# A change to a kernel

A Trainium2 kernel in raw Bass for eight cores. Each change is traced through the code before it is run; then its result is given, and at the end why.

## The inputs

The reference program's inputs, by name, type and shape, before any split over the cores:

~~~text
L0_attn_hidden_states: float32 [8, 512, 128]
L0_attn_Wq: float32 [128, 128]
L0_attn_bq: float32 [128]
L0_attn_Wk: float32 [128, 128]
L0_attn_bk: float32 [128]
L0_attn_Wv: float32 [128, 128]
L0_attn_bv: float32 [128]
L0_attn_Wo: float32 [128, 128]
L0_attn_bo: float32 [128]
L0_attn_dist_emb: float32 [73, 8]
L0_ffn_Win: float32 [128, 64]
L0_ffn_bin_: float32 [64]
L0_ffn_W1: float32 [64, 16]
L0_ffn_b1: float32 [64, 16]
L0_ffn_W2: float32 [64, 16]
L0_ffn_b2: float32 [64]
L0_ffn_Wout: float32 [64, 128]
L0_ffn_bout: float32 [128]
~~~

## The kernel

This version passes the check below. Lines that stand in the diff are not repeated here, as marked.

~~~python
from contextlib import ExitStack
import numpy as np
import concourse.bass as bass
from concourse import mybir
from concourse.bass_utils import run_bass_kernel_spmd
F32 = mybir.dt.float32
F16 = mybir.dt.float16
ALU = mybir.AluOpType
ACT = mybir.ActivationFunctionType
AX_X = mybir.AxisListType.X
NCORES = 8
L, H = 512, 128
NH, D = 16, 8
LEFT, RIGHT = 64, 8
NPOS = LEFT + RIGHT + 1
M, INNER = 64, 16
P = 128
LT = L // P
LN_EPS = 1e-5
SCALE = float(D) ** -0.5
VW = 16
GQ = 16
NPAIR = L // GQ
HG = NH // 2
CH = 64
NCH = L // CH
GC = CH // GQ
BQ = 32
NEXP = NCH * LT
# ... lines 30 to 37 stand in the diff
KW = KL + L
KT0 = RTILE - RBEG
TW = KW - KT0
TL = L - RTILE
YOFF = P + LEFT - J
YL = YOFF + P
YROFF = -J
# ... lines 45 to 58 stand in the diff
AHEAD = 8
ROW, SUMS, TURN, OUT = range(4)
def events():
    ev = [(GC * c + GC - 1 if c in (0, NCH - 1) else GC * c + GC, ROW, c) for c in range(NCH)]
    for lt in range(LT):
        done = AHEAD + 2 * LT * lt + 2 * LT + 1
        ev += [(done + 1, SUMS, lt), (done + 2, TURN, lt), (done + 3, OUT, lt)]
    return sorted(ev)
EVENTS = events()
NSTEP = EVENTS[-1][0] + 1
def ring_slots():
    pair, event, n = {}, {}, 0
    for k in range(NSTEP):
        if k < NPAIR:
            pair[k] = n
            n += 2
        for step, what, i in EVENTS:
            if step == k:
                event[what, i] = n
                n += 1
    return pair, event
PAIR_SLOT, EVENT_SLOT = ring_slots()
def in_band(rt, first, n):
    lt = first // P
    if rt == lt:
        return True
    if rt < lt:
# ... lines 86 to 94 stand in the diff
        def pb(name, shape):
            return ctx.enter_context(nc.psum_tensor(name, shape, F32))
        def sem(name):
            return ctx.enter_context(nc.semaphore(name))
        base = sb("base", [P, LT, H])
        ew = sb("ew", [P, E_END])
# ... lines 101 to 107 stand in the diff
        std = sb("std", [P, LT])
        tmp = sb("tmp", [P, 3, LT])
        rstd = sb("rstd", [P, LT])
# ... lines 111 to 118 stand in the diff
        kl = sb("kl", [P, TW], F16)
        bqc = sb("bqc", [P, NH, NBLK], F16)
# ... lines 121 to 129 stand in the diff
        rden = sb("rden", [P, NH])
        onorm = sb("onorm", [P, NH, D])
        oT = sb("oT", [P, P])
        mcol = sb("mcol", [P, NCH, 2, GC])
        mrow = sb("mrow", [2 * GC, 2, P], F16)
        rows = sb("rows", [P, H])
        s_in = sb("s_in", [P, L // 2])
        relu = sb("relu", [P, INNER, L // 2])
        gT = sb("gT", [P, L // 2])
        ps_a = pb("ps_a", [P, NA, L])
        ps_b = pb("ps_b", [P, 4, L])
        ps_o = pb("ps_o", [P, L])
        ident = ew[:, E_ID:E_ID + P]
# ... lines 143 to 154 stand in the diff
        a_full, a_free, b_full, e_done = sem("a_full"), sem("a_free"), sem("b_full"), sem("e_done")
        p_done, o_free, s_rec = sem("p_done"), sem("o_free"), sem("s_rec")
        r_full, g_mul, g_add, d_out = sem("r_full"), sem("g_mul"), sem("g_add"), sem("d_out")
# ... lines 158 to 195 stand in the diff
                    sp.wait_ge(a_free, EVENT_SLOT[OUT, n] + 1)
                    sp.dma_start(out[n * P:(n + 1) * P], base[:, n]).then_inc(d_out, 16)
# ... lines 198 to 240 stand in the diff
                    nc.gpsimd.tensor_tensor(relu[:, n - 8:n], relu[:, n - 8:n], w2[:, n - 8:n], ALU.mult).then_inc(g_mul, 1)
                pool.wait_ge(g_mul, 2)
                for i in range(NADD):
                    n = INNER >> i + 1
                    if i:
                        pool.wait_ge(g_add, i)
                    nc.gpsimd.tensor_tensor(relu[:, 0:n], relu[:, 0:n], relu[:, n:2 * n], ALU.add).then_inc(g_add, 1)
                pool.wait_ge(g_add, NADD)
                nc.gpsimd.tensor_scalar(gT[:], relu[:, 0], 1.0, col(COL_B2), ALU.mult, ALU.add).then_inc(g_add, 1)
                pool.wait_ge(c_xn, LT)
                pool.wait_ge(c_rows, 1)
                nc.gpsimd.tensor_tensor(base[:], base[:], rows[:].unsqueeze(1).broadcast_to([P, LT, H]), ALU.add).then_inc(c_base, 1)
            @block.tensor
            def _(pe):
                def max_pair(p):
                    n = PAIR_SLOT[p]
# ... lines 257 to 263 stand in the diff
                        if k1 > k0:
                            for s, bank in order:
                                rows64 = slice(64 * s, 64 * s + 64)
                                w = bd[rows64].rearrange("p b h j u -> p (b h j) u")[:, :, p]
                                nc.tensor.matmul(ps_a[:, bank, k0:k1], w, kh[rows64, off + k0:off + k1], start=(k0 == 0), stop=True,
                                                 skip_group_check=True, tile_position=(64 * s, 0))
                    for s, bank in order[::-1]:
                        for b in range(GQ // J):
# ... lines 272 to 281 stand in the diff
                    k0 = RTILE * (rt - 1) if rt > lt else TL + P * rt
                    y0 = YL + P * rt + YROFF if rt > lt else P * rt + YOFF
                    if i >= 2:
# ... lines 285 to 302 stand in the diff
                        pe.wait_ge(o_free, lt)
                    pe.wait_ge(e_done, LT * (2 * lt + 1) + rt + 1)
                    for h in range(NH):
                        m = nc.tensor.matmul(ps_o[32 * (h % 4):32 * (h % 4) + VW, h // 4 * P:(h // 4 + 1) * P], vrow[:, rt, h],
                                             prob[:, lt % 2, rt, :, h], start=(rt == 0 and h < 4), stop=(rt == LT - 1),
                                             skip_group_check=True, tile_position=(0, 32 * (h % 4)))
                    m.then_inc(p_done, 1)
                def event(what, i):
                    n = EVENT_SLOT[what, i]
                    ps = ps_a[:, n % NA]
                    if n >= NA:
                        pe.wait_ge(a_free, n + 1 - NA)
                    if what == ROW:
                        pe.wait_ge(a_free, PAIR_SLOT[GC * i + GC - 1] + 2)
                        m = nc.tensor.transpose(ps[0:2 * GC, 0:P], mcol[:, i].rearrange("p s g -> p (s g)"), ident)
                    if what == SUMS:
                        pe.wait_ge(o_free, i + 1)
                        for qd in range(4):
                            m = nc.tensor.transpose(ps[:, qd * P:(qd + 1) * P], osb[:, qd * P:(qd + 1) * P], ident)
                    if what == TURN:
                        pe.wait_ge(a_free, EVENT_SLOT[SUMS, i] + 1)
                        m = nc.tensor.transpose(ps[:, 0:P], onorm[:].rearrange("p h d -> p (h d)"), ident)
                    if what == OUT:
                        pe.wait_ge(a_free, EVENT_SLOT[TURN, i] + 1)
                        pe.wait_ge(g_add, NADD + 1)
                        nc.tensor.matmul(ps[:, 0:P], oT[:], lw[:, L_WO:L_WO + H], start=True, stop=False)
                        o = L_WOUT + i // 2 * H
                        m = nc.tensor.matmul(ps[:, 0:P], gT[:, i % 2 * P:(i % 2 + 1) * P], lw[:, o:o + H], start=False, stop=True)
                    m.then_inc(a_full, 1)
                pe.wait_ge(d_early, 16)
                for n in range(LT):
                    pe.wait_ge(c_xn, n + 1)
                    nc.tensor.transpose(ps_b[:, n, 0:P], xn[:, n], ident).then_inc(t_full, 1)
# ... lines 336 to 376 stand in the diff
                        values(i // (2 * LT), i % (2 * LT))
                    for step, what, i in EVENTS:
                        if step == k and what != ROW:
                            event(what, i)
            @block.vector
            def _(dve):
                def event(what, i):
                    n = EVENT_SLOT[what, i]
                    ps = ps_a[:, n % NA]
                    dve.wait_ge(a_full, n + 1)
                    if what == ROW:
                        if i >= 2:
                            dve.wait_ge(d_m[i % 2], 16 * GC * (i // 2))
                        nc.vector.tensor_copy(mrow[:, i % 2].rearrange("u (h b j) -> u h b j", h=HG, j=J),
                                              ps[0:2 * GC, 0:P].rearrange("u (b h j) -> u h b j", h=HG, j=J)).then_inc(a_free, 1)
                    if what == SUMS:
                        sums = ps.rearrange("p (h i) -> p h i", h=NH)
                        nc.vector.reciprocal(rden[:], sums[:, :, D]).then_inc(s_rec, 1)
# ... lines 395 to 409 stand in the diff
                for n in range(LT):
                    m = nc.vector.bn_stats(stats[:, n], base[:, n])
                m.then_inc(c_stats, 1)
                dve.wait_ge(c_stats, 1)
                for n in range(LT):
                    m = nc.vector.bn_aggr(mv[:, n], stats[:, n])
                m.then_inc(c_stats, 1)
                dve.wait_ge(c_stats, 2)
                nc.vector.tensor_scalar(var[:], mv[:, :, 1], LN_EPS, None, ALU.add).then_inc(c_var, 1)
                dve.wait_ge(c_var, 2)
                nc.vector.reciprocal(tmp[:, 0], std[:]).then_inc(c_rstd, 1)
                dve.wait_ge(c_rstd, 1)
                nc.vector.scalar_tensor_tensor(out=tmp[:, 1], in0=tmp[:, 0], scalar=-0.5, in1=tmp[:, 0], op0=ALU.mult, op1=ALU.mult).then_inc(c_rstd, 1)
                dve.wait_ge(c_rstd, 2)
                nc.vector.tensor_tensor(tmp[:, 2], tmp[:, 1], var[:], ALU.mult).then_inc(c_rstd, 1)
                dve.wait_ge(c_rstd, 3)
                nc.vector.scalar_tensor_tensor(out=rstd[:], in0=tmp[:, 2], scalar=1.5, in1=tmp[:, 0], op0=ALU.add, op1=ALU.mult).then_inc(c_rstd, 1)
                dve.wait_ge(c_rstd, 4)
                for n in range(LT):
                    nc.vector.tensor_scalar(xn[:, n], base[:, n], mv[:, n, 0:1], rstd[:, n:n + 1], ALU.subtract, ALU.mult).then_inc(c_xn, 1)
                for n in (1, 3):
# ... lines 431 to 461 stand in the diff
                        for i, s in enumerate((1, 0)):
                            dve.wait_ge(a_full, n + i + 1)
                            nc.vector.tensor_reduce(mcol[:, k // GC, s, k % GC:k % GC + 1], ps_a[:, (n + i) % NA], AX_X, ALU.max,
                                                    negate=True).then_inc(a_free, 1)
                    for step, what, i in EVENTS:
                        if step == k:
                            event(what, i)
            @block.scalar
            def _(act):
                act.dma_start(ew[:], early).then_inc(d_early, 16)
                act.wait_ge(d_early, 16)
                nc.scalar.activation(warm[:, 0:1], ew[:, E_ID:E_ID + 1], ACT.Sqrt)
                act.wait_ge(c_var, 1)
                nc.scalar.activation(std[:], var[:], ACT.Sqrt).then_inc(c_var, 1)
# ... lines 476 to 504 stand in the diff
                act.wait_ge(d_late, 16)
                for k in range(INNER):
                    nc.scalar.activation(relu[:, k], s_in[:], ACT.Relu, bias=lw[:, L_B1 + k:L_B1 + k + 1],
                                         scale=lw[:, L_W1 + k:L_W1 + k + 1]).then_inc(r_full, 1)
                def take_sums(lt):
                    act.wait_ge(p_done, LT * (lt + 1))
                    if lt:
                        act.wait_ge(a_free, EVENT_SLOT[SUMS, lt - 1] + 1)
                    nc.scalar.copy(osb[:], ps_o[:]).then_inc(o_free, 1)
                for i in range(NEXP):
                    c, rt = i // LT, i % LT
                    lt = c * CH // P
                    act.wait_ge(b_full, i + 1)
# ... lines 518 to 525 stand in the diff
def lay_out(a):
    def f(name):
# ... lines 528 to 548 stand in the diff
    shapes = (("x", [L, H]), ("early", [P, E_END]), ("late", [P, L_END]), ("toep_raw", [P, YLEN]))
    ins = [nc.dram_tensor(n, s, F32, kind="ExternalInput").ap() for n, s in shapes]
    build(nc, *ins, nc.dram_tensor("out", [L, H], F32, kind="ExternalOutput").ap())
    return nc
def kernel(**inputs):
    hidden = np.asarray(inputs["L0_attn_hidden_states"])
    weights = lay_out(inputs)
    per_core = [{"x": np.ascontiguousarray(hidden[c]), **weights} for c in range(NCORES)]
    r = run_bass_kernel_spmd(build_program(), per_core, core_ids=list(range(NCORES)))
    return np.stack([r.results[c]["out"] for c in range(NCORES)])
~~~

## The check

Each version is built for the chip and then run in the instruction-level simulator with its race detector on. The run must end, and the outputs must be finite and agree with the reference within bounds. A version can fail by a data race, a semaphore race, a deadlock, NaN or inf, wrong values, a read of memory that it has not written, or a refusal by the build. The simulator fills memory that was never written with NaN and refuses most reads of bytes that still belong to an earlier tile.

## Change 1, to the kernel above

~~~diff
--- before.py
+++ after.py
@@ -30,8 +30,8 @@
 J = 4
 NBLK = L // J
 CB = CH // J
-ROWS = 3 * J * D
-U0 = 2 * J * D
+PARTS = 4
+MROW = 3 * 2 * D
 RBEG = GQ + RIGHT
 RTILE = P
 KR, KL = 0, L - RBEG
@@ -45,14 +45,15 @@
 YR = P + J
 YLEN = YL + YR
 E_WQ, E_WK, E_ID, E_COL = 0, H, 2 * H, 3 * H
-COL_BQ, COL_BK, COL_EL, COL_ER, COL_BIN, COL_B2 = range(6)
-NCOL = 6
+COL_BQ, COL_BK, COL_EL, COL_ER, COL_BIN, COL_B2, COL_BV = range(7)
+NCOL = 7
 E_M4 = E_COL + NCOL
 E_M8 = E_M4 + J
-E_END = E_M8 + HG
+E_TL, E_TR, E_LO, E_NLO = (E_M8 + HG + n for n in range(4))
+E_END = E_M8 + HG + 4
 L_WV, L_WO, L_WIN, L_WOUT = 0, H, 2 * H, 2 * H + M
 L_ROW = L_WOUT + 2 * H
-L_W1 = L_ROW + 3 * H
+L_W1 = L_ROW + 2 * H
 L_B1, L_W2 = L_W1 + INNER, L_W1 + 2 * INNER
 L_END = L_W1 + 3 * INNER
 NA = 3
@@ -86,9 +87,8 @@
         return rt * P + P - 1 > first - LEFT
     return rt * P < first + n - 1 + RIGHT
 def build(nc, x, early, late, toep_raw, out):
-    qj_d = [nc.dram_tensor(f"q_blocks_{n}", [J, D, NH, NBLK], F16, kind="Internal").ap() for n in ("hi", "lo")]
-    qn_d = [nc.dram_tensor(f"q_heads_{n}", [4, 4, D, L], F16, kind="Internal").ap() for n in ("hi", "lo")]
-    k_d = [nc.dram_tensor(f"keys_{n}", [4, 32, TW], F16, kind="Internal").ap() for n in ("hi", "lo")]
+    q_d = [nc.dram_tensor(f"q_heads_{n}", [2, 4, 2, D, L], F16, kind="Internal").ap() for n in ("hi", "lo")]
+    k_d = [nc.dram_tensor(f"keys_{n}", [2, 4, 2 * D, TW], F16, kind="Internal").ap() for n in ("hi", "lo")]
     with ExitStack() as ctx:
         def sb(name, shape, dt=F32):
             return ctx.enter_context(nc.sbuf_tensor(name, shape, dt))
@@ -101,7 +101,8 @@
         lw = sb("lw", [P, L_END])
         traw = sb("traw", [P, YLEN])
         toep = sb("toep", [P, YLEN], F16)
-        colc = sb("colc", [P, 3])
+        tlow = sb("tlow", [P, YLEN], F16)
+        colc = sb("colc", [P, 5])
         stats = sb("stats", [P, LT, 6])
         mv = sb("mv", [P, LT, 2])
         var = sb("var", [P, LT])
@@ -111,8 +112,6 @@
         warm = sb("warm", [P, 2])
         xn = sb("xn", [P, LT, H])
         xT = sb("xT", [P, L])
-        qjh = sb("qjh", [P, J, NBLK], F16)
-        qjl = sb("qjl", [P, J, NBLK], F16)
         qnh = sb("qnh", [P, L], F16)
         qnl = sb("qnl", [P, L], F16)
         kh = sb("kh", [P, KW], F16)
@@ -121,9 +120,11 @@
         bq3 = sb("bq3", [P, NBLK, NH, J], F16)
         m4h = sb("m4h", [P, J], F16)
         qbh = sb("qbh", [P, GQ // J, J, NPAIR], F16)
+        qbl = sb("qbl", [P, GQ // J, J, NPAIR], F16)
+        sel = sb("sel", [P, 2, NH, PARTS, D], F16)
         bd = sb("bd", [P, GQ // J, HG, J, NPAIR], F16)
         kst = sb("kst", [P, 4, TW], F16)
-        qbd = sb("qbd", [P, 4, 4, L], F16)
+        qbd = sb("qbd", [P, 4, 2, L], F16)
         vrow = sb("vrow", [P, LT, NH, VW])
         prob = sb("prob", [P, 2, LT, P // BQ, NH, BQ])
         osb = sb("osb", [P, L])
@@ -143,12 +144,13 @@
         def col(n):
             return ew[:, E_COL + n:E_COL + n + 1]
         d_x, d_early, d_late, d_toep = sem("d_x"), sem("d_early"), sem("d_late"), sem("d_toep")
-        d_bqc, d_kst, d_qbd = [sem(f"d_bqc{a}") for a in range(3)], sem("d_kst"), sem("d_qbd")
-        d_qj, d_qn, d_k = ([sem(f"{n}_{x}") for x in ("hi", "lo")] for n in ("d_qj", "d_qn", "d_k"))
+        d_kst, d_qbd = sem("d_kst"), sem("d_qbd")
+        d_q, d_k = ([sem(f"{n}_{x}") for x in ("hi", "lo")] for n in ("d_q", "d_k"))
         c_stats, c_var, c_rstd, c_col, c_xn = sem("c_stats"), sem("c_var"), sem("c_rstd"), sem("c_col"), sem("c_xn")
         t_full, c_xTa, c_xTd = sem("t_full"), sem("c_xTa"), sem("c_xTd")
-        q_full, k_full, v_full, s_full = sem("q_full"), sem("k_full"), sem("v_full"), sem("s_full")
-        c_qh, c_ql, c_kh, c_kl, c_toep, c_toepl = (sem(n) for n in ("c_qh", "c_ql", "c_kh", "c_kl", "c_toep", "c_toepl"))
+        q_full, k_full, v_full, s_full, b_sel = sem("q_full"), sem("k_full"), sem("v_full"), sem("s_full"), sem("b_sel")
+        c_qn, c_qnl, c_qbl, c_kh, c_kl, c_toep, c_toepl = (sem(n) for n in ("c_qn", "c_qnl", "c_qbl", "c_kh", "c_kl", "c_toep", "c_toepl"))
+        c_sel, c_bqc, h_turn = sem("c_sel"), sem("c_bqc"), sem("h_turn")
         c_v, c_s, c_base, c_rows, c_m4 = sem("c_v"), sem("c_s"), sem("c_base"), sem("c_rows"), sem("c_m4")
         c_qb, c_bd, c_qbd0, c_kst0, c_po = sem("c_qb"), sem("c_bd"), sem("c_qbd0"), sem("c_kst0"), sem("c_po")
         c_bq0, c_bqp = sem("c_bq0"), sem("c_bqp")
@@ -158,38 +160,35 @@
         d_m = [sem("d_m0"), sem("d_m1")]
         NQDMA = 12
         NADD = INNER.bit_length() - 1
-        def store_blocks(eng, x, src):
-            for j in range(J):
-                eng.dma_start(qj_d[x][j].rearrange("d h b -> h d b"), src[:, j]).then_inc(d_qj[x], 16)
-        def load_blocks(eng, a, x):
-            eng.dma_start(bqc[32 * a:32 * a + 32], qj_d[x].rearrange("j d h b -> (j d) h b")).then_inc(d_bqc[a], 16)
         def load_diagonal(eng, a, x):
-            for r in range(4):
-                row = 32 * a + 8 * r
-                eng.dma_start(qbd[row:row + D, :, r], qn_d[x][:, r].rearrange("s d q -> d s q")).then_inc(d_qbd, 16)
+            for g in range(2):
+                for r in range(2):
+                    row = 64 * g + 2 * D * a + D * r
+                    eng.dma_start(qbd[row:row + D, :, r], q_d[x][g, :, r].rearrange("s d q -> d s q")).then_inc(d_qbd, 16)
         def load_keys(eng, a, x):
-            eng.dma_start(kst[32 * a:32 * a + 32], k_d[x].rearrange("s r k -> r s k")).then_inc(d_kst, 16)
+            for g in range(2):
+                row = 64 * g + 2 * D * a
+                eng.dma_start(kst[row:row + 2 * D], k_d[x][g].rearrange("s r k -> r s k")).then_inc(d_kst, 16)
         with nc.Block() as block:
             @block.sync
             def _(sp):
                 sp.dma_start(base[:], x.rearrange("(t p) f -> p t f", p=P)).then_inc(d_x, 16)
                 sp.dma_start(traw[:], toep_raw).then_inc(d_toep, 16)
                 sp.dma_start(lw[:], late).then_inc(d_late, 16)
-                sp.wait_ge(c_qh, 1)
-                store_blocks(sp, 0, qjh)
-                sp.wait_ge(d_qj[0], 16 * J)
-                load_blocks(sp, 2, 0)
-                sp.wait_ge(c_ql, 1)
-                store_blocks(sp, 1, qjl)
-                load_blocks(sp, 0, 0)
-                sp.wait_ge(d_qj[1], 16 * J)
-                load_blocks(sp, 1, 1)
+                sp.wait_ge(c_qn, 1)
+                sp.dma_start(q_d[0].rearrange("g s r d q -> (g s r d) q"), qnh[:]).then_inc(d_q[0], 16)
+                sp.wait_ge(c_qnl, 1)
+                sp.dma_start(q_d[1].rearrange("g s r d q -> (g s r d) q"), qnl[:]).then_inc(d_q[1], 16)
+                sp.wait_ge(d_q[0], 16)
+                sp.wait_ge(c_qbd0, 1)
+                load_diagonal(sp, 0, 0)
+                load_diagonal(sp, 1, 0)
+                sp.wait_ge(d_q[1], 16)
+                load_diagonal(sp, 2, 1)
                 for c in range(NCH):
                     sp.wait_ge(a_free, EVENT_SLOT[ROW, c] + 1)
-                    if c == 0:
-                        sp.wait_ge(c_qbd0, 4)
                     for u in range(GC):
-                        dst = bass.AP(qbd, 96 * 16 * L + CH * c + GQ * u, [[16 * L, 1], [L, NH], [1, GQ]])
+                        dst = bass.AP(qbd, MROW * 8 * L + CH * c + GQ * u, [[64 * 8 * L, 2], [L, HG], [1, GQ]])
                         src = bass.AP(mrow, u * 2 * P + c % 2 * P, [[GC * 2 * P, 2], [GQ, HG], [1, GQ]])
                         sp.dma_start(dst, src).then_inc(d_m[c % 2], 16)
                 for n in range(LT):
@@ -198,43 +197,25 @@
                 sp.wait_ge(d_out, 16 * LT)
             @block.gpsimd
             def _(pool):
-                nc.gpsimd.memset(kst[96:P].rearrange("p s k -> p (s k)"), 1.0).then_inc(c_kst0, 1)
-                pool.wait_ge(c_kst0, 1)
-                for s in range(4):
-                    nc.gpsimd.memset(qbd[:, s].rearrange("p r q -> p (r q)").bitcast(F32), 0.0).then_inc(c_qbd0, 1)
+                ones = float(np.array([0x3C003C00], np.uint32).view(np.float32)[0])
+                nc.gpsimd.memset(kst[:].rearrange("p s k -> p (s k)").bitcast(F32), ones).then_inc(c_kst0, 1)
+                nc.gpsimd.memset(sel[:].rearrange("p x h a d -> p (x h a d)").bitcast(F32), 0.0).then_inc(c_sel, 1)
+                nc.gpsimd.memset(qbd[:].rearrange("p s r q -> p (s r q)").bitcast(F32), 0.0).then_inc(c_qbd0, 1)
                 pool.wait_ge(d_early, 16)
                 nc.gpsimd.tensor_copy(m4h[:], ew[:, E_M4:E_M4 + J]).then_inc(c_m4, 1)
+                pool.wait_ge(c_sel, 1)
+                for x, a in ((0, 0), (0, 1), (1, 2)):
+                    nc.gpsimd.tensor_copy(sel[:, x, :, a], ident.rearrange("p (h d) -> p h d", d=D)).then_inc(c_sel, 1)
                 pool.wait_ge(d_late, 16)
-                nc.gpsimd.tensor_tensor(rows[:], lw[:, L_ROW + H:L_ROW + 2 * H], lw[:, L_ROW + 2 * H:L_ROW + 3 * H], ALU.add).then_inc(c_rows, 1)
-                pool.wait_ge(c_qh, 2)
-                pool.dma_start(qn_d[0].rearrange("s r d q -> (s r d) q"), qnh[:]).then_inc(d_qn[0], 16)
-                pool.wait_ge(d_qn[0], 16)
-                pool.wait_ge(c_qbd0, 4)
-                load_diagonal(pool, 0, 0)
-                load_diagonal(pool, 1, 0)
-                pool.wait_ge(c_ql, 2)
-                pool.dma_start(qn_d[1].rearrange("s r d q -> (s r d) q"), qnl[:]).then_inc(d_qn[1], 16)
-                pool.wait_ge(d_qn[1], 16)
-                load_diagonal(pool, 2, 1)
+                nc.gpsimd.tensor_tensor(rows[:], lw[:, L_ROW:L_ROW + H], lw[:, L_ROW + H:L_ROW + 2 * H], ALU.add).then_inc(c_rows, 1)
                 pool.wait_ge(c_m4, 1)
-                def spread(first, r0, r1):
-                    b = slice(first, first + 8)
-                    shape = [r1 - r0, 8, NH, J]
-                    nc.gpsimd.tensor_tensor(bq3[r0:r1, b], bqc[r0:r1, :, b].rearrange("p h b -> p b h").unsqueeze(3).broadcast_to(shape),
-                                            m4h[r0:r1].unsqueeze(1).unsqueeze(1).broadcast_to(shape), ALU.mult).then_inc(c_bqp, 1)
-                for a in range(3):
-                    pool.wait_ge(d_bqc[a], 16)
-                pool.wait_ge(c_rows, 1)
-                for first in (CB, CB + 8):
-                    spread(first, 0, ROWS)
-                pool.wait_ge(c_bqp, 2)
-                for first in (0, 8):
-                    spread(first, 0, U0)
-                pool.wait_ge(c_bqp, 4)
-                for c in range(2, NCH):
-                    for first in (CB * c, CB * c + 8):
-                        spread(first, 0, ROWS)
-                pool.wait_ge(c_bqp, 2 * NCH)
+                pool.wait_ge(c_bqc, 4)
+                for n in range(1, NCH):
+                    for first in (CB * n, CB * n + 8):
+                        b = slice(first, first + 8)
+                        shape = [P, 8, NH, J]
+                        nc.gpsimd.tensor_tensor(bq3[:, b], bqc[:, :, b].rearrange("p h b -> p b h").unsqueeze(3).broadcast_to(shape),
+                                                m4h[:].unsqueeze(1).unsqueeze(1).broadcast_to(shape), ALU.mult).then_inc(c_bqp, 1)
                 w2 = lw[:, L_W2:L_W2 + INNER].unsqueeze(2).broadcast_to([P, INNER, L // 2])
                 for i, n in enumerate((8, INNER)):
                     pool.wait_ge(r_full, n)
@@ -257,7 +238,7 @@
                     if n + 1 >= NA:
                         pe.wait_ge(a_free, n + 2 - NA)
                     if p % GC == 0 and p > 0:
-                        pe.wait_ge(c_bqp, 2 if p == GC else 4 + 2 * (p // GC - 1))
+                        pe.wait_ge(c_bqp, 2 * (p // GC))
                     c1 = min(L, GQ * p + RBEG)
                     order = ((0, (n + 1) % NA), (1, n % NA))
                     for k0, k1, off in ((0, c1, KL), (c1, L, KR - RBEG)):
@@ -272,10 +253,11 @@
                             q0 = GQ * p + J * b
                             k0 = max(0, q0 - LEFT)
                             y = k0 - q0 + YOFF
-                            m = nc.tensor.matmul(ps_a[32 * b:32 * b + 32, bank, k0:c1], bq3[U0:ROWS, q0 // J, HG * s:HG * s + HG].rearrange("p h j -> p (h j)"),
-                                                 toep[U0:ROWS, y:y + c1 - k0], start=False, stop=True, skip_group_check=True,
-                                                 tile_position=(U0, 32 * b))
+                            m = nc.tensor.matmul(ps_a[32 * b:32 * b + 32, bank, k0:c1], bq3[:, q0 // J, HG * s:HG * s + HG].rearrange("p h j -> p (h j)"),
+                                                 toep[:, y:y + c1 - k0], start=False, stop=True, skip_group_check=True,
+                                                 tile_position=(0, 32 * b))
                         m.then_inc(a_full, 1)
+                n_turn = [0]
                 def exp_unit(i):
                     c, rt = i // LT, i % LT
                     lt = c * CH // P
@@ -285,18 +267,33 @@
                         pe.wait_ge(e_done, i - 1)
                     if rt == 0:
                         pe.wait_ge(d_m[c % 2], 16 * GC * (c // 2 + 1))
-                    banks = [ps_b[:, 2 * (i % 2) + n].rearrange("p (h q) -> p h q", q=BQ) for n in range(2)]
-                    for s in range(4):
-                        for n in range(2):
-                            q0 = CH * c + BQ * n
-                            m = nc.tensor.matmul(banks[n][:, 4 * s:4 * s + 4], kst[:, s, k0:k0 + P], qbd[:, s, :, q0:q0 + BQ],
-                                                 start=(s == 0), stop=True, skip_group_check=True)
-                    for n in range(2):
-                        for b in range(BQ // J):
-                            q0 = CH * c + BQ * n + J * b
-                            if in_band(rt, q0, J):
-                                m = nc.tensor.matmul(banks[n][:, :, J * b:J * b + J], toep[0:ROWS, y0 - q0:y0 - q0 + P],
-                                                     bq3[0:ROWS, q0 // J], start=False, stop=True, skip_group_check=True)
+                    q0, bank = CH * c, 2 * (i % 2)
+                    blocks = [q for q in range(q0, q0 + CH, J) if in_band(rt, q, J)]
+                    if not blocks:
+                        for s in range(4):
+                            for g in range(2):
+                                rows64 = slice(64 * g, 64 * g + 64)
+                                m = nc.tensor.matmul(ps_b[:, bank + g, 2 * CH * s:2 * CH * (s + 1)].rearrange("p (r q) -> p r q", r=2),
+                                                     kst[rows64, s, k0:k0 + P], qbd[rows64, s, :, q0:q0 + CH],
+                                                     start=(s == 0), stop=True, skip_group_check=True, tile_position=(64 * g, 0))
+                    else:
+                        banks = [ps_b[:, bank + n].rearrange("p (h q) -> p h q", q=BQ) for n in range(2)]
+                        n_turn[0] += 1
+                        for turn in range(2):
+                            if turn:
+                                pe.wait_ge(h_turn, n_turn[0])
+                            for s in range(4):
+                                for g in range(2):
+                                    n = (g + turn) % 2
+                                    rows64, h = slice(64 * g, 64 * g + 64), 8 * g + 2 * s
+                                    m = nc.tensor.matmul(banks[n][:, h:h + 2], kst[rows64, s, k0:k0 + P], qbd[rows64, s, :, q0 + BQ * n:q0 + BQ * (n + 1)],
+                                                         start=(turn == 0 and s == 0), stop=True, skip_group_check=True, tile_position=(64 * g, 0))
+                            if not turn:
+                                m.then_inc(h_turn, 1)
+                            for q in blocks[turn * len(blocks) // 2:(turn + 1) * len(blocks) // 2]:
+                                n, at = (q - q0) // BQ, q % BQ
+                                m = nc.tensor.matmul(banks[n][:, :, at:at + J], toep[:, y0 - q:y0 - q + P], bq3[:, q // J],
+                                                     start=False, stop=True, skip_group_check=True)
                     m.then_inc(b_full, 1)
                 def values(lt, rt):
                     if rt == 0 and lt:
@@ -336,41 +333,55 @@
                 pe.wait_ge(c_xTa, 2)
                 pe.wait_ge(c_xTd, 2)
                 nc.tensor.matmul(ps_a[:, 0], ew[:, E_WQ:E_WQ + H], xT[:], start=True, stop=True).then_inc(q_full, 1)
-                nc.tensor.matmul(ps_a[:, 1], ew[:, E_WK:E_WK + H], xT[:], start=True, stop=True).then_inc(k_full, 1)
+                nc.tensor.matmul(ps_a[:, 2], ew[:, E_WK:E_WK + H], xT[:], start=True, stop=True).then_inc(k_full, 1)
+                pe.wait_ge(c_sel, 4)
+                for x in range(2):
+                    if x:
+                        pe.wait_ge(c_qbl, 1)
+                    else:
+                        pe.wait_ge(c_qb, 1)
+                    for h in range(NH):
+                        for j in range(J):
+                            o = h % 4 * NBLK
+                            m = nc.tensor.matmul(ps_b[32 * j:32 * j + 32, h // 4, o:o + NBLK].rearrange("p (b u) -> p b u", b=GQ // J),
+                                                 sel[:, x, h].rearrange("p a d -> p (a d)"), (qbl if x else qbh)[:, :, j],
+                                                 start=(x == 0 and h % 4 == 0), stop=True, skip_group_check=True, tile_position=(0, 32 * j))
+                m.then_inc(b_sel, 1)
                 pe.wait_ge(d_late, 16)
-                for n in range(LT):
-                    m = nc.tensor.matmul(ps_b[:, 0, n * P:(n + 1) * P], xT[:, n * P:(n + 1) * P], lw[:, L_WV:L_WV + H],
-                                         start=(n == 0), stop=True, skip_group_check=True)
-                m.then_inc(v_full, 1)
+                pe.wait_ge(c_po, 2)
                 for h in range(2):
-                    m = nc.tensor.matmul(ps_b[M * h:M * h + M, 1, 0:L // 2], lw[:, L_WIN:L_WIN + M], xT[:, h * (L // 2):(h + 1) * (L // 2)],
+                    m = nc.tensor.matmul(ps_o[M * h:M * h + M, 0:L // 2], lw[:, L_WIN:L_WIN + M], xT[:, h * (L // 2):(h + 1) * (L // 2)],
                                          start=True, stop=True)
                 m.then_inc(s_full, 1)
                 pe.wait_ge(c_bd, 1)
                 pe.wait_ge(c_kh, 2)
-                pe.wait_ge(c_ql, 2)
-                pe.wait_ge(c_kl, 2)
-                pe.wait_ge(c_toep, 2)
+                pe.wait_ge(c_qbl, 1)
+                pe.wait_ge(c_qnl, 1)
+                pe.wait_ge(c_toepl, 2)
                 pe.wait_ge(c_bq0, 1)
                 for k in range(NSTEP):
+                    if k == 1:
+                        pe.wait_ge(c_bq0, 2)
+                        pe.wait_ge(c_kl, 2)
                     if k < NPAIR:
                         max_pair(k)
+                    if k == 1:
+                        pe.wait_ge(c_bqc, 4)
+                        for n in range(LT):
+                            m = nc.tensor.matmul(ps_b[:, 0, n * P:(n + 1) * P], xT[:, n * P:(n + 1) * P], lw[:, L_WV:L_WV + H],
+                                                 start=(n == 0), stop=True, skip_group_check=True)
+                        m.then_inc(v_full, 1)
                     for step, what, i in EVENTS:
                         if step == k and what == ROW:
                             event(what, i)
                     i = k - AHEAD
                     if i == 0:
-                        pe.wait_ge(d_kst, 16 * 3)
-                        pe.wait_ge(c_kst0, 1)
+                        pe.wait_ge(d_kst, 16 * 6)
                         pe.wait_ge(d_qbd, 16 * NQDMA)
-                        pe.wait_ge(c_toepl, 2)
-                        pe.wait_ge(c_bqp, 4)
                         pe.wait_ge(c_v, 1)
+                        pe.wait_ge(c_po, 1)
                         pe.wait_ge(c_s, 1)
-                        pe.wait_ge(c_po, 1)
                     if 0 <= i < NEXP:
-                        if i % LT == 0 and i > 0:
-                            pe.wait_ge(c_bqp, 4 + 2 * (i // LT - 1))
                         exp_unit(i)
                     i -= LT + 1
                     if 0 <= i < NEXP and i % (2 * LT) < LT:
@@ -395,15 +406,15 @@
                         dve.wait_ge(s_rec, i + 1)
                         nc.vector.tensor_tensor(onorm[:], sums[:, :, 0:D], rden[:].unsqueeze(2).broadcast_to([P, NH, D]), ALU.mult).then_inc(a_free, 1)
                     if what == TURN:
-                        nc.vector.tensor_copy(oT[:], ps[:, 0:P]).then_inc(a_free, 1)
+                        nc.vector.tensor_scalar(oT[:], ps[:, 0:P], col(COL_BV), None, ALU.add).then_inc(a_free, 1)
                     if what == OUT:
                         dve.wait_ge(c_base, 1)
                         nc.vector.tensor_tensor(base[:, i], base[:, i], ps[:, 0:P], ALU.add).then_inc(a_free, 1)
                 nc.vector.memset(vrow[:, :, :, D:VW], 1.0).then_inc(c_po, 1)
                 nc.vector.memset(ps_o[:], 0.0).then_inc(c_po, 1)
                 dve.wait_ge(d_early, 16)
-                nc.vector.tensor_scalar(colc[:, 0:1], col(COL_EL), -1.0, None, ALU.mult).then_inc(c_col, 1)
-                nc.vector.tensor_scalar(colc[:, 1:2], col(COL_ER), -1.0, None, ALU.mult).then_inc(c_col, 1)
+                for n, e in enumerate((E_TL, E_TR)):
+                    nc.vector.tensor_scalar(colc[:, n:n + 1], ew[:, e:e + 1], ew[:, E_NLO:E_NLO + 1], None, ALU.mult).then_inc(c_col, 1)
                 nc.vector.scalar_tensor_tensor(out=colc[:, 2:3], in0=col(COL_ER), scalar=col(COL_EL), in1=col(COL_BK),
                                                op0=ALU.subtract, op1=ALU.add).then_inc(c_col, 1)
                 dve.wait_ge(d_x, 16)
@@ -431,31 +442,33 @@
                     dve.wait_ge(t_full, n + 1)
                     nc.vector.tensor_copy(xT[:, n * P:(n + 1) * P], ps_b[:, n, 0:P]).then_inc(c_xTd, 1)
                 dve.wait_ge(c_toep, 2)
-                for y0, y1, e in ((0, YL, COL_EL), (YL, YLEN, COL_ER)):
-                    nc.vector.scalar_tensor_tensor(out=toep[0:32, y0:y1], in0=traw[0:32, y0:y1], scalar=ew[0:32, E_COL + e:E_COL + e + 1],
-                                                   in1=toep[0:32, y0:y1], op0=ALU.subtract, op1=ALU.subtract).then_inc(c_toepl, 1)
+                for y0, y1, e in ((0, YL, E_TL), (YL, YLEN, E_TR)):
+                    nc.vector.scalar_tensor_tensor(out=toep[:, y0:y1], in0=traw[:, y0:y1], scalar=ew[:, e:e + 1],
+                                                   in1=tlow[:, y0:y1], op0=ALU.subtract, op1=ALU.subtract).then_inc(c_toepl, 1)
                 dve.wait_ge(c_qb, 1)
-                for h in range(HG):
+                for h in range(HG // 2):
+                    nc.vector.tensor_scalar(bd[:, :, h], qbh[:], ew[:, E_M8 + h:E_M8 + h + 1], None, ALU.mult)
+                dve.wait_ge(c_qn, 1)
+                nc.vector.scalar_tensor_tensor(out=qbl[:], in0=ps_a[:, 0].rearrange("p (u b j) -> p b j u", b=GQ // J, j=J), scalar=col(COL_BQ), in1=qbh[:],
+                                               op0=ALU.add, op1=ALU.subtract).then_inc(c_qbl, 1)
+                nc.vector.scalar_tensor_tensor(out=qnl[:], in0=ps_a[:, 0], scalar=col(COL_BQ), in1=qnh[:], op0=ALU.add, op1=ALU.subtract).then_inc(c_qnl, 1)
+                for h in range(HG // 2, HG):
                     m = nc.vector.tensor_scalar(bd[:, :, h], qbh[:], ew[:, E_M8 + h:E_M8 + h + 1], None, ALU.mult)
                 m.then_inc(c_bd, 1)
-                dve.wait_ge(c_qh, 2)
-                nc.vector.scalar_tensor_tensor(out=qjl[:], in0=ps_a[:, 0].rearrange("p (b j) -> p j b", j=J), scalar=col(COL_BQ), in1=qjh[:],
-                                               op0=ALU.add, op1=ALU.subtract).then_inc(c_ql, 1)
-                nc.vector.scalar_tensor_tensor(out=qnl[:], in0=ps_a[:, 0], scalar=col(COL_BQ), in1=qnh[:], op0=ALU.add, op1=ALU.subtract).then_inc(c_ql, 1)
                 dve.wait_ge(c_kh, 2)
-                nc.vector.scalar_tensor_tensor(out=kl[:, 0:TL], in0=ps_a[:, 1, RTILE:L], scalar=colc[:, 2:3], in1=kh[:, KT0:KL],
+                nc.vector.scalar_tensor_tensor(out=kl[:, 0:TL], in0=ps_a[:, 2, RTILE:L], scalar=colc[:, 2:3], in1=kh[:, KT0:KL],
                                                op0=ALU.add, op1=ALU.subtract).then_inc(c_kl, 1)
-                nc.vector.scalar_tensor_tensor(out=kl[:, TL:TW], in0=ps_a[:, 1], scalar=col(COL_BK), in1=kh[:, KL:KW],
+                dve.wait_ge(b_sel, 1)
+                dve.wait_ge(c_m4, 1)
+                for u0, u1 in ((0, 1), (1, GC)):
+                    for u in range(u0, u1):
+                        shape = [P, GQ // J, NH, J]
+                        m = nc.vector.tensor_tensor(bq3[:, u * GQ // J:(u + 1) * GQ // J],
+                                                    ps_b[:].rearrange("p n (h b u) -> p b (n h) u", h=4, b=GQ // J)[:, :, :, u].unsqueeze(3).broadcast_to(shape),
+                                                    m4h[:].unsqueeze(1).unsqueeze(1).broadcast_to(shape), ALU.mult)
+                    m.then_inc(c_bq0, 1)
+                nc.vector.scalar_tensor_tensor(out=kl[:, TL:TW], in0=ps_a[:, 2], scalar=col(COL_BK), in1=kh[:, KL:KW],
                                                op0=ALU.add, op1=ALU.subtract).then_inc(c_kl, 1)
-                dve.wait_ge(d_bqc[2], 16)
-                dve.wait_ge(c_m4, 1)
-                shape = [32, CB, NH, J]
-                nc.vector.tensor_tensor(bq3[U0:ROWS, 0:CB], bqc[U0:ROWS, :, 0:CB].rearrange("p h b -> p b h").unsqueeze(3).broadcast_to(shape),
-                                        m4h[U0:ROWS].unsqueeze(1).unsqueeze(1).broadcast_to(shape), ALU.mult).then_inc(c_bq0, 1)
-                dve.wait_ge(v_full, 1)
-                nc.vector.tensor_tensor(vrow[:, :, :, 0:D], ps_b[:, 0].rearrange("p (n h d) -> p n h d", n=LT, h=NH),
-                                        lw[:, L_ROW:L_ROW + H].unsqueeze(1).broadcast_to([P, LT, H]).rearrange("p n (h d) -> p n h d", h=NH),
-                                        ALU.add).then_inc(c_v, 1)
                 for k in range(NSTEP):
                     if k < NPAIR:
                         n = PAIR_SLOT[k]
@@ -476,29 +489,35 @@
                 nc.scalar.activation(warm[:, 1:2], ew[:, E_ID:E_ID + 1], ACT.Exp)
                 act.wait_ge(d_toep, 16)
                 act.wait_ge(c_col, 2)
-                nc.scalar.activation(toep[:, 0:YL], traw[:, 0:YL], ACT.Identity, bias=colc[:, 0:1], scale=1.0).then_inc(c_toep, 1)
-                nc.scalar.activation(toep[:, YL:YLEN], traw[:, YL:YLEN], ACT.Identity, bias=colc[:, 1:2], scale=1.0).then_inc(c_toep, 1)
+                lo = ew[:, E_LO:E_LO + 1]
+                nc.scalar.activation(tlow[:, 0:YL], traw[:, 0:YL], ACT.Identity, bias=colc[:, 0:1], scale=lo).then_inc(c_toep, 1)
+                nc.scalar.activation(tlow[:, YL:YLEN], traw[:, YL:YLEN], ACT.Identity, bias=colc[:, 1:2], scale=lo).then_inc(c_toep, 1)
                 for n in (0, 2):
                     act.wait_ge(t_full, n + 1)
                     nc.scalar.copy(xT[:, n * P:(n + 1) * P], ps_b[:, n, 0:P]).then_inc(c_xTa, 1)
                 act.wait_ge(q_full, 1)
-                nc.scalar.activation(qjh[:], ps_a[:, 0].rearrange("p (b j) -> p j b", j=J), ACT.Identity, bias=col(COL_BQ), scale=1.0).then_inc(c_qh, 1)
                 nc.scalar.activation(qbh[:], ps_a[:, 0].rearrange("p (u b j) -> p b j u", b=GQ // J, j=J), ACT.Identity, bias=col(COL_BQ),
                                      scale=1.0).then_inc(c_qb, 1)
-                nc.scalar.activation(qnh[:], ps_a[:, 0], ACT.Identity, bias=col(COL_BQ), scale=1.0).then_inc(c_qh, 1)
+                nc.scalar.activation(qnh[:], ps_a[:, 0], ACT.Identity, bias=col(COL_BQ), scale=1.0).then_inc(c_qn, 1)
                 act.wait_ge(k_full, 1)
                 act.wait_ge(c_col, 3)
-                nc.scalar.activation(kh[:, KL:KW], ps_a[:, 1], ACT.Identity, bias=col(COL_BK), scale=1.0).then_inc(c_kh, 1)
-                nc.scalar.activation(kh[:, KR:KL], ps_a[:, 1, RBEG:L], ACT.Identity, bias=colc[:, 2:3], scale=1.0).then_inc(c_kh, 1)
+                nc.scalar.activation(kh[:, KL:KW], ps_a[:, 2], ACT.Identity, bias=col(COL_BK), scale=1.0).then_inc(c_kh, 1)
+                nc.scalar.activation(kh[:, KR:KL], ps_a[:, 2, RBEG:L], ACT.Identity, bias=colc[:, 2:3], scale=1.0).then_inc(c_kh, 1)
                 act.wait_ge(c_kh, 2)
-                act.dma_start(k_d[0].rearrange("s r k -> (s r) k"), kh[:, KT0:KW]).then_inc(d_k[0], 16)
+                act.dma_start(k_d[0].rearrange("g s r k -> (g s r) k"), kh[:, KT0:KW]).then_inc(d_k[0], 16)
                 act.wait_ge(s_full, 1)
-                nc.scalar.activation(s_in[:], ps_b[:, 1, 0:L // 2], ACT.Identity, bias=col(COL_BIN), scale=1.0).then_inc(c_s, 1)
-                act.wait_ge(c_kl, 2)
-                act.dma_start(k_d[1].rearrange("s r k -> (s r) k"), kl[:]).then_inc(d_k[1], 16)
+                nc.scalar.activation(s_in[:], ps_o[:, 0:L // 2], ACT.Identity, bias=col(COL_BIN), scale=1.0).then_inc(c_s, 1)
                 act.wait_ge(d_k[0], 16)
+                act.wait_ge(c_kst0, 1)
                 load_keys(act, 0, 0)
                 load_keys(act, 2, 0)
+                act.wait_ge(c_bq0, 2)
+                for n in range(4):
+                    nc.scalar.copy(bqc[:, 4 * n:4 * n + 4].rearrange("p h (u b) -> p h b u", b=GQ // J), ps_b[:, n].rearrange("p (h b u) -> p h b u", h=4, b=GQ // J)).then_inc(c_bqc, 1)
+                act.wait_ge(c_kl, 2)
+                act.dma_start(k_d[1].rearrange("g s r k -> (g s r) k"), kl[:]).then_inc(d_k[1], 16)
+                act.wait_ge(v_full, 1)
+                nc.scalar.copy(vrow[:, :, :, 0:D], ps_b[:, 0].rearrange("p (n h d) -> p n h d", n=LT, h=NH)).then_inc(c_v, 1)
                 act.wait_ge(d_k[1], 16)
                 load_keys(act, 1, 1)
                 act.wait_ge(c_s, 1)
@@ -518,8 +537,13 @@
                     if lt >= 2:
                         act.wait_ge(p_done, LT * (lt - 2) + rt + 1)
                     q = c % 2 * 2
-                    nc.scalar.activation(prob[:, lt % 2, rt, q:q + 2], ps_b[:, 2 * (i % 2):2 * (i % 2) + 2].rearrange("p n (h q) -> p n h q", q=BQ),
-                                         ACT.Exp, scale=SCALE).then_inc(e_done, 1)
+                    dst = prob[:, lt % 2, rt, q:q + 2]
+                    src = ps_b[:, 2 * (i % 2):2 * (i % 2) + 2].rearrange("p n m -> p (n m)")
+                    if any(in_band(rt, first, J) for first in range(c * CH, c * CH + CH, J)):
+                        dst, src = dst.rearrange("p n h q -> p (n h q)"), src
+                    else:
+                        dst, src = dst.rearrange("p n h q -> p h n q"), src.rearrange("p (h n q) -> p h n q", n=2, q=BQ)
+                    nc.scalar.activation(dst, src, ACT.Exp, scale=SCALE).then_inc(e_done, 1)
                     if i % (2 * LT) == 1 and i > 1:
                         take_sums(i // (2 * LT) - 1)
                 take_sums(LT - 1)
@@ -528,21 +552,25 @@
         return np.asarray(a[name])
     emb = f("L0_attn_dist_emb")
     p = np.arange(P)
+    part = p // D % PARTS
+    low = (part == 1).astype(np.float32)
     early = np.concatenate([
         f("L0_attn_Wq").T, f("L0_attn_Wk").T, np.eye(P, dtype=np.float32),
         f("L0_attn_bq")[:, None], f("L0_attn_bk")[:, None], emb[0][p % D][:, None], emb[NPOS - 1][p % D][:, None],
         f("L0_ffn_bin_")[p % M][:, None], f("L0_ffn_b2")[p % M][:, None],
-        (p[:, None] // D % J == np.arange(J)).astype(np.float32),
-        (p[:, None] // D % HG == np.arange(HG)).astype(np.float32)], axis=1)
+        f("L0_attn_bv")[:, None], (p[:, None] // 32 == np.arange(J)).astype(np.float32),
+        (p[:, None] // D % HG == np.arange(HG)).astype(np.float32),
+        np.where(part < 3, emb[0][p % D], 0)[:, None], np.where(part < 3, emb[NPOS - 1][p % D], 0)[:, None],
+        low[:, None], -low[:, None]], axis=1)
     wout = np.zeros((P, 2, H), np.float32)
     for h in range(2):
         wout[M * h:M * h + M, h] = f("L0_ffn_Wout")
-    rows = [np.broadcast_to(f(n)[None], (P, H)) for n in ("L0_attn_bv", "L0_attn_bo", "L0_ffn_bout")]
+    rows = [np.broadcast_to(f(n)[None], (P, H)) for n in ("L0_attn_bo", "L0_ffn_bout")]
     inner = [np.concatenate([f(n)] * 2, axis=0) for n in ("L0_ffn_W1", "L0_ffn_b1", "L0_ffn_W2")]
     late = np.concatenate([f("L0_attn_Wv").T, f("L0_attn_Wo").T, f("L0_ffn_Win"), wout.reshape(P, 2 * H), *rows, *inner], axis=1)
     y = np.concatenate([np.arange(YL) - YOFF, np.arange(YR) - YROFF])
-    at = np.clip(y[None] - (p // D % J)[:, None], -LEFT, RIGHT) + LEFT
-    raw = emb[at, (p % D)[:, None]]
+    at = np.clip(y[None] - (p // 32)[:, None], -LEFT, RIGHT) + LEFT
+    raw = np.where(part[:, None] < 3, emb[at, (p % D)[:, None]], 0).astype(np.float32)
     return {n: np.ascontiguousarray(v) for n, v in (("early", early), ("late", late), ("toep_raw", raw))}
 def build_program():
     nc = bass.Bass("TRN2", target_bir_lowering=False)
~~~

### Trace

**Step 1. Hunks, in order.**
- Constants: `PARTS = 4`, `MROW = 48`, a `COL_BV` column, four mask columns `E_TL..E_NLO`, and `L_ROW` cut to two rows.
- DRAM: `q_d` and `k_d` are regrouped as (g, s, …).
- SBUF: `tlow`, `qbl`, `sel` are new, `qjh/qjl` go, and `qbd` is halved.
- Semaphores: `b_sel`, `c_sel`, `c_bqc`, `c_qbl`, `c_qnl`, `h_turn` are new.
- SP: q stores, diagonal loads, and the row-maximum DMA at a 64-partition step.
- Pool: whole-tile memsets, `sel`, and spreads for chunks 1..7.
- PE: K=128 toep matmuls, two-turn score units, K projection in bank 2, select matmuls into `ps_b`, s into `ps_o`, V at k=1.
- DVE: toep, `qbl`, `bq3` chunk 0 from PSUM, and `bv` added at TURN.
- ACT: `tlow`, four `bqc` copies, the `vrow` copy, and a two-layout exp.
- Host: matching tables.

**Step 2. Host columns.** The order is bq, bk, el, er, bin, b2, bv (7), m4 (4), m8 (8), TL, TR, low, -low, which matches `E_M8 + HG + n`. `late` carries bo and bout at `L_ROW` and `L_ROW+H`, and the Pool add reads exactly those. Closed.

**Step 3. Toep parts.** Is `tlow` the high half on part 1 only? `bias=colc` is -tl·low and `scale=lo`, so it is low·(raw-tl) rounded to F16. DVE waits `c_toep` 2 and forms raw-tl-tlow. That gives high, residual, high and 0 for parts 0..3. DVE's read of `traw` follows ACT's `d_toep` wait through `c_toep`. PE waits `c_toepl` 2.

**Step 4. Select matmuls.** `sel` is cleared (`c_sel` 1), then three copies bring it to 4, and PE waits 4. For x=0, parts 0 and 1 give q high; for x=1, part 2 gives q low; part 3 stays 0. Output goes to partitions 32j.., bank h//4, columns h%4·128 + 32b + u. `start` is set only at x=0, h%4==0, once per bank and quadrant j; later columns find clear bits and overwrite, and x=1 accumulates. All use row position 0 with different column tiles, which the Trainium skill's PSUM page allows to share a bank. The earlier `ps_b` transposes have been read, because PE waited `c_xTa` 2 and `c_xTd` 2. The operands are covered by `c_qb` and `c_qbl`.

**Step 5. bq3.** For u=0 DVE writes blocks 0..3, then u=1..3 write 4..15, so chunk 0 (`CB` = 16) is complete. The merge `(n h)` has strides 512 and 4·128, so it is one regular dimension; there is one PSUM input, and three free dimensions 4×16×4. Pair 0 needs blocks 0..3 and `c_bq0` 1; at k=1 PE waits 2. Pool does chunks 1..7, two increments each: at p=4 the wait is 2, at p=16 it is 8, at p=28 it is 14, the total. Exp chunk c begins at step 8+4c, after pair chunk c has been waited on. `bqc` column u·4+b matches the `(u b)` view, and Pool waits `c_bqc` 4.

**Step 6. ps_a banks.** q is in bank 0, k in bank 2. Pair 0 uses banks 1 and 0. PE first waits `c_qbl` and `c_qnl`; ACT's reads ended before these, as DVE waited `c_qn`. Pair 1 has slots 2 and 3, banks 2 and 0. Is `kl`'s second read of bank 2 over? `if k == 1` waits `c_kl` 2 before `max_pair(1)`. ACT's bank-2 reads are covered by `c_kh` 2. DVE reads bank 2 only after `c_kh` 2, so ACT does not collide there.

**Step 7. ps_b and ps_o handover.** DVE reads four banks after `b_sel`; ACT's `bqc` copies wait `c_bq0` 2, so the two do not overlap. V writes bank 0 after `c_bqc` 4; ACT reads it after `v_full`; the first exp unit waits `c_v`. For `ps_o`, PE waits `c_po` 2 before s, and `c_s` before any value matmul. Do s leftovers hurt? At rt=0, h=0..3 each clear one quadrant's bits, so value rows are fresh. Rows 16..31 of a quadrant keep finite numbers, which the SUMS view never uses (`0:D` and `D` of 32).

**Step 8. Waiting cycles.** PE at k=1 needs `c_bqc`, which needs ACT past `s_full` (PE, pre-loop), `d_k[0]` and `c_bq0` 2 (DVE, pre-loop). DVE's pre-loop waits are `b_sel`, `c_m4`, `c_kh`, none needing k=1. `max_pair(1)` needs `a_free` 1 from DVE's k=0. ACT's `v_full` wait comes after its `bqc` increments. No cycle appears.

**Step 9. Diagonal and keys.** Row 64g+16a+8r takes head 8g+2s+r. Parts are q high, high, low against k high, low, high. Counts: 3·4=12 equals `NQDMA`; 3·2=6. The maximum row starts at 48·8·L, steps 64 partitions in dim 0, and steps L through slots 2s+r: head order holds. `kst` rows 48..63 are ones (0x3C003C00 as two F16 ones), `qbd` rows 49..63 zeros. Both memsets precede the loads by `c_kst0` and `c_qbd0`, and so precede PE through `d_kst` and `d_qbd`. SP's maximum DMAs also follow `c_qbd0`.

**Step 10. Score units.** Without a band, row tile 64g writes only bank+g. With a band, turn 0 puts g in bank g, and turn 1 swaps. Can g=1 in turn 1 meet g=0 of turn 0 in bank 0? The last turn-0 matmul increments `h_turn`; the TensorE page says matmuls complete in program order, so the wait at `n_turn[0]` covers both groups. The toep matmuls between the turns use all 128 rows and are unwaited; they occupy both row groups, and PE is in order. This is the place with least support: the skill names different row tiles, not a full-height tile followed by a half.

Bits: `start` occurs only in turn 0, s=0. Toep then overwrites heads whose bits are clear, and turn 1 adds where a bit is set and overwrites elsewhere. Every head/query gets its score once; each block occurs in exactly one half. With one block, turn 0 takes none and turn 1 takes it, and `m` still carries `b_full`.

**Step 11. Exp layouts.** In band, flat (n h q) on both sides. Otherwise the column is h·64+n·32+q, since g·512+s·128+r·64 = 64h; the `p h n q` views agree. ACT's band test iterates the same blocks as PE's.

**Step 12. V bias.** `vrow` omits bv; TURN adds it per partition h·8+d after normalisation, where the weights sum to one. `vrow`'s ones columns are disjoint from the copy, and `c_po` covers them. SBUF shrinks: `qbd` loses 8 KiB and the additions are about 4 KiB.

**Step 13. Weighing.** No fault was found. The riskiest new access is turn 1's swapped banks, closed by `pe.wait_ge(h_turn, n_turn[0])`; the remaining doubt is the unwaited full-height toep matmul before it, and the many regrouped views at build. The forecast is a pass.

Verdict before the run: it passes the check (chance of passing: 82 in 100).

### Result

The version passed the check. It also gave the right result on a Trainium2 chip.

## Why change 1 passed

A near version failed with a data race:

~~~text
PsumBankConflict: PSUM bank conflict (core 0): PE WRITE(ps_b) and the earlier PE WRITE(ps_b) both use PSUM bank 4, partitions 0-31, and nothing orders them: the earlier instruction is PE instruction #258 and engine PE is only synchronized with PE instructions through #237. PSUM collision: two Tensor Engine matmuls from different row tiles (stationary operands at SBUF partitions 64 and 0, tiling mode 64x128) write the same PSUM bank quadrant (partitions 0-127 and 0-127) without ordering. The PE array runs different row tiles of one tiling mode concurrently; on trn2 this is NRT error 1004 (PSUM_COLLISION) at 4 or more fp32 columns per matmul and silently wrong sums at 1-2 columns.
[cut]
~~~

From that version to this one:

~~~diff
--- before.py
+++ after.py
@@ -151,5 +151,5 @@
         q_full, k_full, v_full, s_full, b_sel = sem("q_full"), sem("k_full"), sem("v_full"), sem("s_full"), sem("b_sel")
         c_qn, c_qnl, c_qbl, c_kh, c_kl, c_toep, c_toepl = (sem(n) for n in ("c_qn", "c_qnl", "c_qbl", "c_kh", "c_kl", "c_toep", "c_toepl"))
-        c_sel, c_bqc = sem("c_sel"), sem("c_bqc")
+        c_sel, c_bqc, h_turn = sem("c_sel"), sem("c_bqc"), sem("h_turn")
         c_v, c_s, c_base, c_rows, c_m4 = sem("c_v"), sem("c_s"), sem("c_base"), sem("c_rows"), sem("c_m4")
         c_qb, c_bd, c_qbd0, c_kst0, c_po = sem("c_qb"), sem("c_bd"), sem("c_qbd0"), sem("c_kst0"), sem("c_po")
@@ -258,4 +258,5 @@
                                                  tile_position=(0, 32 * b))
                         m.then_inc(a_full, 1)
+                n_turn = [0]
                 def exp_unit(i):
                     c, rt = i // LT, i % LT
@@ -278,5 +279,8 @@
                     else:
                         banks = [ps_b[:, bank + n].rearrange("p (h q) -> p h q", q=BQ) for n in range(2)]
+                        n_turn[0] += 1
                         for turn in range(2):
+                            if turn:
+                                pe.wait_ge(h_turn, n_turn[0])
                             for s in range(4):
                                 for g in range(2):
@@ -285,4 +289,6 @@
                                     m = nc.tensor.matmul(banks[n][:, h:h + 2], kst[rows64, s, k0:k0 + P], qbd[rows64, s, :, q0 + BQ * n:q0 + BQ * (n + 1)],
                                                          start=(turn == 0 and s == 0), stop=True, skip_group_check=True, tile_position=(64 * g, 0))
+                            if not turn:
+                                m.then_inc(h_turn, 1)
                             for q in blocks[turn * len(blocks) // 2:(turn + 1) * len(blocks) // 2]:
                                 n, at = (q - q0) // BQ, q % BQ
~~~

The likeliest break is in the banded score unit. Turn 0 writes group g into `banks[g]`, and turn 1 swaps them through `n = (g + turn) % 2`, so each bank receives matmuls from row tile 0 and row tile 64 within one unit. The deciding rule stands in the skill's PSUM page and in the message: different row tiles of one tiling mode must not write one bank and quadrant unordered, and queue order alone does not separate them.

`m.then_inc(h_turn, 1)` sits on the last turn-0 matmul (s=3, g=1), and `pe.wait_ge(h_turn, n_turn[0])` stands before turn 1. The TensorE page says matmuls complete in program order, so that one increment covers both groups. `n_turn[0]` rises once per banded unit, as the increment does.

The near version lacks only this semaphore, counter, wait and increment. Its message gives PE against PE on `ps_b`, bank 4, mode 64x128, operands at partitions 64 and 0. With `ps_a` in banks 0-2, bank 4 is likely `ps_b` index 1: turn 0, g=1 against turn 1, g=0. The lines are not named in the message. Unbanded units keep group g in `bank + g`, so their tiles do not share a bank. The chip run was right for this version; no chip run of the near version is shown.

The trace in hindsight. Step 10 decided it, with the right cause. It worked the bank 0 crossing; the message likely shows the mirror one in bank 1, and the same wait covers both. Step 8 is false in "DVE's pre-loop waits are `b_sel`, `c_m4`, `c_kh`": the printed waits also include `t_full`, `c_toep`, `c_qb` and `c_qn`, all met before k=1, so its conclusion stands. The counts of 12 diagonal loads, 6 key loads, 14 spreads and about 4 KiB added (3,996 bytes) recount correctly. The doubt in steps 10 and 13 over unwaited full-height toep matmuls did not stop the check or the right chip result; no general rule follows from it.

To carry over. When a change splits a TensorE contraction into row tiles at partitions 0 and 64, list which tile writes each PSUM bank and quadrant, and where two tiles of one tiling mode meet look for a wait that covers the earlier matmul's completion, or an explicit drain, between them.
